# Expert FFN routing: spare rows for empty slot lanes, their blanking in the first phase, and the shape of the gather source

A Trainium2 kernel in raw Bass, reviewed for correctness before it was run.

## The reference

~~~python
import numpy as np
import jax
import jax.numpy as jnp
def _softmax(x, axis=-1):
    return jax.nn.softmax(x, axis=axis)
def _gelu(x):
    return jax.nn.gelu(x, approximate=True)
def _silu(x):
    return jax.nn.silu(x)
def _sigmoid(x):
    return jax.nn.sigmoid(x)
def _layernorm(x, axis=-1, eps=1e-05):
    m = jnp.mean(x, axis=axis, keepdims=True)
    v = jnp.var(x, axis=axis, keepdims=True)
    return (x - m) / jnp.sqrt(v + eps)
def _scatter_add(tgt, idx, src, axis=0):
    return tgt.at[idx].add(src)
def _segment_sum(src, seg, n):
    return jax.ops.segment_sum(src, seg, n)
kernel_name = 'mk_decoder_preln_d1_seqx_r4_8d1f09'
def setup_inputs(seed: int=0):
    np.random.seed(seed)
    _w = jnp.asarray
    def _rec_inputs():
        import jax
        import jax.numpy as jnp
        _rk = jax.random.key(seed)
        x = -0.0003929 + 0.9999 * jax.random.normal(jax.random.fold_in(_rk, 1), (32, 112, 512), jnp.float32)
        _lenS = 112 - jax.random.randint(jax.random.fold_in(_rk, 7), (32,), 0, max(1, 112 // 4) + 1, jnp.int32)
        _lenS2 = 375 - jax.random.randint(jax.random.fold_in(_rk, 8), (32,), 0, max(1, 375 // 4) + 1, jnp.int32)
        _ctx_1024P = jax.random.normal(jax.random.fold_in(_rk, 11), (32, 16, 256), jnp.float32)
        _ctx_1024c = jax.random.dirichlet(jax.random.fold_in(_rk, 511), 0.3 * jnp.ones((16,), jnp.float32), (32, 375))
        _ctx_1024t = jnp.einsum('bsk,bkd->bsd', _ctx_1024c, _ctx_1024P)
        _ctx_1024t = _ctx_1024t * jax.lax.rsqrt(jnp.mean(jnp.square(_ctx_1024t)) + 1e-12) * 0.953939
        ctx_1024 = -0.000494167 + 1.00018 * (_ctx_1024t + 0.3 * jax.random.normal(jax.random.fold_in(_rk, 611), (32, 375, 256), jnp.float32))
        _validS = jnp.arange(112)[None, :] < _lenS[:, None]
        _validS2 = jnp.arange(375)[None, :] < _lenS2[:, None]
        _causal = jnp.tril(jnp.ones((112, 112), dtype=bool))
        mask_BxS2_bf1 = jnp.ones((32, 375), dtype=bool)
        return (x, ctx_1024, mask_BxS2_bf1)
    x, ctx_1024, mask_BxS2_bf1 = _rec_inputs()
    def _L0_attn_setup():
        import jax, jax.numpy as jnp
        import numpy as np
        EMBED_DIM = 512
        NUM_HEADS = 16
        HEAD_DIM = EMBED_DIM // NUM_HEADS
        NUM_KV_GROUPS = 2
        WINDOW = 64
        KV_DIM = NUM_KV_GROUPS * HEAD_DIM
        key = jax.random.key(seed)
        ks = jax.random.split(key, 9)
        B, L, C = (2, 1024, EMBED_DIM)
        s = 1.0 / np.sqrt(C)
        return {'x': jax.random.normal(ks[0], (B, L, C), dtype=jnp.float32), 'Wq': jax.random.normal(ks[1], (C, C), dtype=jnp.float32) * s, 'bq': jnp.zeros((C,), dtype=jnp.float32), 'Wk': jax.random.normal(ks[2], (C, KV_DIM), dtype=jnp.float32) * s, 'bk': jnp.zeros((KV_DIM,), dtype=jnp.float32), 'Wv': jax.random.normal(ks[3], (C, KV_DIM), dtype=jnp.float32) * s, 'bv': jnp.zeros((KV_DIM,), dtype=jnp.float32), 'Wo': jax.random.normal(ks[4], (C, C), dtype=jnp.float32) * s, 'bo': jnp.zeros((C,), dtype=jnp.float32)}
    _L0_attn_all = _L0_attn_setup()
    _L0_attn_in = {k: v for k, v in _L0_attn_all.items() if k in ('Wq', 'bq', 'Wk', 'bk', 'Wv', 'bv', 'Wo', 'bo')}
    del _L0_attn_all
    def _L0_xattn_setup():
        import jax, jax.numpy as jnp
        import numpy as np
        N_HEADS = 16
        N_KV_HEADS = 8
        HEAD_DIM = 128
        D_TEXT = 512
        D_VISION = 256
        GROUPS = N_HEADS // N_KV_HEADS
        key = jax.random.key(seed)
        ks = jax.random.split(key, 6)
        B, T_text, T_vis = (4, 512, 144)
        text_hidden = jax.random.normal(ks[0], (B, T_text, D_TEXT), dtype=jnp.float32)
        vision_tokens = jax.random.normal(ks[1], (B, T_vis, D_VISION), dtype=jnp.float32)
        vision_mask = jnp.ones((B, T_vis), dtype=bool)
        s = 0.02
        Wq = jax.random.normal(ks[2], (D_TEXT, N_HEADS * HEAD_DIM), dtype=jnp.float32) * s
        Wk = jax.random.normal(ks[3], (D_VISION, N_KV_HEADS * HEAD_DIM), dtype=jnp.float32) * s
        Wv = jax.random.normal(ks[4], (D_VISION, N_KV_HEADS * HEAD_DIM), dtype=jnp.float32) * s
        Wo = jax.random.normal(ks[5], (N_HEADS * HEAD_DIM, D_TEXT), dtype=jnp.float32) * s
        return {'text_hidden': text_hidden, 'vision_tokens': vision_tokens, 'vision_mask': vision_mask, 'Wq': Wq, 'Wk': Wk, 'Wv': Wv, 'Wo': Wo}
    _L0_xattn_all = _L0_xattn_setup()
    _L0_xattn_in = {k: v for k, v in _L0_xattn_all.items() if k in ('Wq', 'Wk', 'Wv', 'Wo')}
    del _L0_xattn_all
    def _L0_ffn_setup():
        import jax, jax.numpy as jnp
        import numpy as np
        B, S, H, E = (4, 512, 512, 8)
        key = jax.random.key(seed)
        k_x, k_wg, k_w, k_b = jax.random.split(key, 4)
        x = jax.random.normal(k_x, (B, S, H), dtype=jnp.float32)
        wg = jax.random.normal(k_wg, (H, E), dtype=jnp.float32) * (1.0 / np.sqrt(H))
        W = jax.random.normal(k_w, (E, H, H), dtype=jnp.float32) * (1.0 / np.sqrt(H))
        b = jax.random.normal(k_b, (E, H), dtype=jnp.float32) * 0.01
        return {'x': x, 'wg': wg, 'W': W, 'b': b}
    _L0_ffn_all = _L0_ffn_setup()
    _L0_ffn_in = {k: v for k, v in _L0_ffn_all.items() if k in ('wg', 'W', 'b')}
    del _L0_ffn_all
    return {'x': x, 'ctx_1024': ctx_1024, 'mask_BxS2_bf1': mask_BxS2_bf1, 'L0_attn_Wq': _L0_attn_in['Wq'], 'L0_attn_bq': _L0_attn_in['bq'], 'L0_attn_Wk': _L0_attn_in['Wk'], 'L0_attn_bk': _L0_attn_in['bk'], 'L0_attn_Wv': _L0_attn_in['Wv'], 'L0_attn_bv': _L0_attn_in['bv'], 'L0_attn_Wo': _L0_attn_in['Wo'], 'L0_attn_bo': _L0_attn_in['bo'], 'L0_xattn_Wq': _L0_xattn_in['Wq'], 'L0_xattn_Wk': _L0_xattn_in['Wk'], 'L0_xattn_Wv': _L0_xattn_in['Wv'], 'L0_xattn_Wo': _L0_xattn_in['Wo'], 'L0_ffn_wg': _L0_ffn_in['wg'], 'L0_ffn_W': _L0_ffn_in['W'], 'L0_ffn_b': _L0_ffn_in['b']}
def reference(x, ctx_1024, mask_BxS2_bf1, L0_attn_Wq, L0_attn_bq, L0_attn_Wk, L0_attn_bk, L0_attn_Wv, L0_attn_bv, L0_attn_Wo, L0_attn_bo, L0_xattn_Wq, L0_xattn_Wk, L0_xattn_Wv, L0_xattn_Wo, L0_ffn_wg, L0_ffn_W, L0_ffn_b):
    import jax
    import jax.numpy as jnp
    def _L0_attn_ref(x, Wq, bq, Wk, bk, Wv, bv, Wo, bo):
        import jax, jax.numpy as jnp
        import numpy as np
        EMBED_DIM = 512
        NUM_HEADS = 16
        HEAD_DIM = EMBED_DIM // NUM_HEADS
        NUM_KV_GROUPS = 2
        WINDOW = 64
        KV_DIM = NUM_KV_GROUPS * HEAD_DIM
        B, L, C = x.shape
        W = WINDOW
        H, G, D = (NUM_HEADS, NUM_KV_GROUPS, HEAD_DIM)
        R = H // G
        pad_l = (W - L % W) % W
        xp = jnp.pad(x, ((0, 0), (0, pad_l), (0, 0)))
        Lp = xp.shape[1]
        q = (xp @ Wq + bq).reshape(B, Lp, H, D).transpose(0, 2, 1, 3)
        k = (xp @ Wk + bk).reshape(B, Lp, G, D).transpose(0, 2, 1, 3)
        v = (xp @ Wv + bv).reshape(B, Lp, G, D).transpose(0, 2, 1, 3)
        num_windows = (Lp - W) // (W // 2) + 1
        starts = jnp.arange(num_windows) * (W // 2)
        idx = starts[:, None] + jnp.arange(W)
        qw = q[:, :, idx, :]
        kw = k[:, :, idx, :]
        vw = v[:, :, idx, :]
        qg = qw.reshape(B, R, G, num_windows, W, D)
        scale = 1.0 / np.sqrt(D)
        scores = jnp.einsum('brgnqd,bgnkd->brgnqk', qg, kw) * scale
        attn = jax.nn.softmax(scores, axis=-1)
        og = jnp.einsum('brgnqk,bgnkd->brgnqd', attn, vw)
        o = og.reshape(B, H, num_windows, W, D)
        o = o.transpose(0, 2, 3, 1, 4).reshape(B, num_windows * W, H * D)
        o = o[:, :L, :]
        return o @ Wo + bo
    def _L0_xattn_ref(text_hidden, vision_tokens, vision_mask, Wq, Wk, Wv, Wo):
        import jax, jax.numpy as jnp
        import numpy as np
        N_HEADS = 16
        N_KV_HEADS = 8
        HEAD_DIM = 128
        D_TEXT = 512
        D_VISION = 256
        GROUPS = N_HEADS // N_KV_HEADS
        B, T_text, _ = text_hidden.shape
        T_vis = vision_tokens.shape[1]
        scale = jnp.float32(np.sqrt(HEAD_DIM))
        q = (text_hidden @ Wq).reshape(B, T_text, N_HEADS, HEAD_DIM).transpose(0, 2, 1, 3)
        k = (vision_tokens @ Wk).reshape(B, T_vis, N_KV_HEADS, HEAD_DIM).transpose(0, 2, 1, 3)
        v = (vision_tokens @ Wv).reshape(B, T_vis, N_KV_HEADS, HEAD_DIM).transpose(0, 2, 1, 3)
        k = jnp.repeat(k, GROUPS, axis=1)
        v = jnp.repeat(v, GROUPS, axis=1)
        scores = jnp.einsum('bhtd,bhsd->bhts', q, k) / scale
        mask = vision_mask[:, None, None, :]
        scores = jnp.where(mask, scores, -jnp.inf)
        attn = jax.nn.softmax(scores, axis=-1)
        attn = jnp.nan_to_num(attn, nan=0.0)
        out = jnp.einsum('bhts,bhsd->bhtd', attn, v)
        out = out.transpose(0, 2, 1, 3).reshape(B, T_text, N_HEADS * HEAD_DIM)
        return out @ Wo
    def _L0_ffn_ref(x, wg, W, b):
        import jax, jax.numpy as jnp
        import numpy as np
        B, S, H, E = (4, 512, 512, 8)
        Bv, Sv, Hv = x.shape
        Ev = W.shape[0]
        xt = x.reshape(-1, Hv)
        logits = xt @ wg
        probs = jax.nn.softmax(logits, axis=-1)
        idx = jnp.argmax(probs, axis=-1)
        gate = jnp.take_along_axis(probs, idx[:, None], axis=1)
        onehot = jax.nn.one_hot(idx, Ev, dtype=x.dtype)
        expert_out = jnp.einsum('nh,eoh->neo', xt, W) + b[None, :, :]
        combine = onehot * gate
        out = jnp.einsum('ne,neo->no', combine, expert_out)
        return out.reshape(Bv, Sv, Hv)
    x = x + _L0_attn_ref(_layernorm(x, axis=-1), L0_attn_Wq, L0_attn_bq, L0_attn_Wk, L0_attn_bk, L0_attn_Wv, L0_attn_bv, L0_attn_Wo, L0_attn_bo)
    x = x + _L0_xattn_ref(_layernorm(x, axis=-1), ctx_1024, mask_BxS2_bf1, L0_xattn_Wq, L0_xattn_Wk, L0_xattn_Wv, L0_xattn_Wo)
    x = x + _L0_ffn_ref(_layernorm(x, axis=-1), L0_ffn_wg, L0_ffn_W, L0_ffn_b)
    return x
_drawn_inputs = setup_inputs
def setup_inputs(seed=0):
    import zlib
    import numpy as np
    out = dict(_drawn_inputs(seed))
    spreads = {'L0_attn_bq': (0.0, 0.1),
     'L0_attn_bk': (0.0, 0.8),
     'L0_attn_bv': (0.0, 0.1),
     'L0_attn_bo': (0.0, 0.1)}
    factors = {'L0_xattn_Wq': 2.68, 'L0_ffn_b': 8.0}
    for name, (base, spread) in spreads.items():
        noise = np.random.default_rng([zlib.crc32(name.encode()), seed]).standard_normal(out[name].shape)
        drawn = base * np.exp(spread * noise) if base else spread * noise
        out[name] = jnp.asarray(drawn.astype(out[name].dtype))
    for name, factor in factors.items():
        out[name] = (out[name] * factor).astype(out[name].dtype)
    return out
~~~

## The kernel before

This version failed with a data race:

~~~text
RaceCondition: Single-core race (core 0)
WRITE(out_0_dram) without proper synchronization with prior op WRITE(out_0_dram) that updates m_out_done3 to 16, but this WRITE only waited on m_out_done3 >= 0 since its last clear or decrement (640 increments before that are not counted). Both are SDMA packets (numbered per (queue, engine) ring, over the whole run, in the order their producers registered them): prior is packet #14 on SWDGE queue 0 (qPoolDynamic) engine 11; current is packet #20 on SWDGE queue 0 (qPoolDynamic) engine 11: same ring (engine 11), but no packet from #14 up to (not including) #20 carries DMB or WB, and a bit on the [cut]
Prior Instruction I-33940 :  PL DMACopy out=[dt.float32@out_0_dram_set:[[512, 4096], [1, 512]]] in=[dt.float32@m_y_set+1536:[[2048, 128], [1, 512]], dt.uint32@m_index_set+3:[[35, 128], [1, 1]], R[Pool_last_index_33938]] queue=qPoolDynamic mode=Copy oob_is_err=True cce_op=AluOpType.bypass single_packet=False ant_dge_precooked=False  update:S[m_out_done3]+=16
Current Instruction I-33961 :  PL DMACopy out=[dt.float32@out_0_dram_set:[[512, 4096], [1, 512]]] in=[dt.float32@m_y_set+1024:[[2048, 128], [1, 512]], dt.uint32@m_index_set+6:[[35, 128], [1, 1]], R[Pool_last_index_33959]] queue=qPoolDynamic mode=Copy oob_is_err=True cce_op=AluOpType.bypass single_packet=False ant_dge_precooked=False  update:S[m_out_done2]+=16
~~~

Parts that the change does not touch are left out, as marked.

~~~python
from contextlib import ExitStack, contextmanager
import numpy as np
import concourse.bass as bass
from concourse import mybir
F32 = mybir.dt.float32
F32R = mybir.dt.float32r
I32 = mybir.dt.int32
U32 = mybir.dt.uint32
ALU = mybir.AluOpType
ACT = mybir.ActivationFunctionType
AX = mybir.AxisListType
P = 128
HI, LO = 0, 1
PASSES = ((HI, HI), (HI, LO), (LO, HI))
NEG = 1.0e30
class Turn:
    def __init__(self, at, reg=None):
        self.at, self.reg = at, reg
    def count(self, per, more):
        if self.reg is None:
            return self.at * per + more
        return self.reg * per + (self.at * per + more)
    def before(self):
        return Turn(self.at - 1, self.reg)
def make_identity(pool, tile, done):
    pool.memset(tile, 0.0).then_inc(done, 1)
    pool.wait_ge(done, 1)
    pool.affine_select(out=tile, in_=tile, compare_op=ALU.not_equal, fill=1.0, base=0,
                       pattern=[[-1, tile.shape[-1]]], channel_multiplier=1).then_inc(done, 1)
@contextmanager
def semaphores(nc, phase):
    used = []
    def sem(name):
        used.append(nc.alloc_semaphore(name=f"{phase}_{name}"))
# ... lines 35 to 38 left out
class Fills:
# ... lines 40 to 69 left out
    def bank(self, turn, fill):
        base = self.before(Turn(1) if turn.reg is not None else turn)
        return (base + self.flat(self.which(turn)).index(fill)) % self.banks
    def free(self, turn, fill):
        if turn.reg is None and self.until(turn, fill) <= self.banks:
            return 0
        return self.until(turn, fill) - self.banks
def window_attention(nc, B, T, x, Wq, bq, Wk, bk, Wv, bv, Wo, bo, x1, h2T, blanks, rest, copies):
    C = x.shape[2]
    KC = C // P
    WIN, D = 64, 32
    HEADS = C // D
    R0, R1 = WIN, T - WIN
    QT, KT = WIN // 2 + R1, WIN // 2 + WIN
    TB = 4
    TURNS = B // TB
    SCALE = float(1.0 / np.sqrt(D))
    EPS = 1e-5
    KQ = [("K", 0)] + [("Q", m) for m in range(KC)]
    HEAD = [[("N", s) for s in range(TB)] + KQ]
    FULL = [
# ... lines 91 to 95 left out
    FIRST = [[f for f in fs if not (f[0] == "A" and s < 1 or f[0] == "O" and s < 2 or f[0] == "M" and s < 3)]
             for s, fs in enumerate(FULL)]
    LAST = [[f for f in fs if f[0] not in "NKQ"] for fs in FULL]
    TAIL = [[("O", 0), ("A", 0), ("M", 0)], [("O", 1), ("M", 1)], [("M", 2)]]
    fills = Fills(HEAD, FIRST, FULL, LAST, TAIL, TURNS, 4)
    AHEAD = [([0], [1]), ([2], []), ([3], []), ([], [])]
    HALVED = "KQVWANM"
    def back(turn, s, n):
        return (turn, s - n) if s >= n else (turn.before(), s - n + TB)
    with ExitStack() as stack:
        def sb(name, shape, dt=F32):
            return stack.enter_context(nc.sbuf_tensor(f"w_{name}", shape, dt))
# ... lines 108 to 135 left out
        R = blanks.shape[1]
        mark = sb("mark", [1, 1])
        blank = sb("blank", [P, R])
        mv1, mv2 = sb("mv1", [T, 2, 2]), sb("mv2", [T, 2, 2])
        rs1, rs2 = sb("rs1", [T, 2, 1]), sb("rs2", [T, 2, 1])
        nb1, nb2 = sb("nb1", [T, 2, 1]), sb("nb2", [T, 2, 1])
        def bank(name):
            return stack.enter_context(nc.psum_tensor(f"w_{name}", [P, 512], F32))
# ... lines 144 to 150 left out
        xr_in = [sem(f"xr_in{s}") for s in range(TB)]
        blank_made, blank_out = sem("blank_made"), sem("blank_out")
        copied = [sem(f"copied{n}") for n in range(len(copies))]
        x1_out = [sem(f"x1_out{s}") for s in range(TB)]
# ... lines 155 to 171 left out
        N_KV = 2
        rooms = [stage[:, 0, :], stage[:, 1, :], h2[:].rearrange("t n c -> t (n c)"),
                 probs[:].rearrange("t u h k -> t (u h k)")]
        ROOMS = len(rooms)
# ... lines 176 to 178 left out
        KQ_PLAN = 3
        with nc.Block() as block:
            loop = TURNS - 2
            @block.sync
            def _(sp):
# ... lines 184 to 213 left out
                        .then_inc(b_in, 16)
                for e in range(2):
                    sp.dma_start(bks[e * kv:(e + 1) * kv, :], bk.rearrange("(p a) -> p a", a=1)).then_inc(b_in, 16)
                    sp.dma_start(bvs[e * kv:(e + 1) * kv, :], bv.rearrange("(p a) -> p a", a=1)).then_inc(b_in, 16)
                sp.dma_start(bos[:], bo.rearrange("(a n) -> a n", a=1).to_broadcast([T, C])).then_inc(b_in, 16)
                for n, what in enumerate(plan[ROOMS:], ROOMS):
                    sp.wait_ge(w_lo, n - ROOMS + 1)
                    load_w(n, what)
                def store_x1(turn, s, at, f):
                    n = turn.count(TB, s)
                    n = sp.snap(n) if turn.reg is not None else n
                    sp.wait_ge(fill_done, fills.until(at, f))
                    sp.nop(nofuse=True)
                    sp.dma_start(x1[bass.ds(n, 1)].rearrange("a t c -> (a t) c"), xr[:, s, :]).then_inc(x1_out[s], 16)
                def store_h2(turn, s, at, f):
                    t = turn.count(TB * T, (s - 1) * T)
                    t = sp.snap(t) if turn.reg is not None else t
                    sp.wait_ge(fill_done, fills.until(at, f))
                    sp.nop(nofuse=True)
                    sp.dma_start(h2T[:, :, bass.ds(t, 2 * T)].rearrange("c p t -> p c t"), hs[:, s // 2]) \
                        .then_inc(h2_out[s // 2], 16)
                def stores(turn, s, fs):
                    for f in fs:
                        if f[0] == "O":
                            store_x1(*back(turn, s, 2), turn, f)
                        if f[0] == "M" and (s - 3) % 2:
                            store_h2(*back(turn, s, 3), turn, f)
                def turn_of(turn, last=False):
                    for s, fs in enumerate(fills.lists[fills.which(turn)]):
                        if s == 0 and not last:
                            for n in range(TB):
                                load_xa(Turn(turn.at + 1, turn.reg), n, turn.count(TB, n + 1))
                        load_xr(turn, s)
                        stores(turn, s, fs)
                sp.wait_ge(blank_made, 1)
                turn_of(Turn(0))
                with sp.Fori(0, loop) as j:
                    turn_of(Turn(1, j))
                sp.dma_start(blanks, blank[:]).then_inc(blank_out, 16)
                for n in range(rest.shape[0] // P):
                    sp.dma_start(rest[n * P:(n + 1) * P, :], blank[:, 0:C]).then_inc(blank_out, 16)
                turn_of(Turn(TURNS - 1), last=True)
                for s, fs in enumerate(TAIL):
                    stores(Turn(TURNS), s, fs)
                sp.wait_ge(blank_out, 16 * (1 + rest.shape[0] // P))
                for done in copied:
                    sp.wait_ge(done, 16)
                for s in range(TB):
                    sp.wait_ge(x1_out[s], 16 * TURNS)
                for s in range(2):
                    sp.wait_ge(h2_out[s], 16 * TURNS)
            B_ALL = 16 * (KC + 5)
            @block.gpsimd
            def _(pool):
                make_identity(pool, ident[:], ident_done)
                pool.wait_ge(power_ready, 1)
                def factors(turn, s, mv, rs, nb, mv_ready, ve_ready, pw_ready, rs_ready):
                    par = s % 2
                    pool.wait_ge(mv_ready, turn.count(TB, s + 1))
                    pool.nop(nofuse=True)
                    pool.tensor_scalar(rs[:, par, :], mv[:, par, 1:2], EPS, None, ALU.add).then_inc(ve_ready, 1)
                    pool.wait_ge(ve_ready, turn.count(TB, s + 1))
                    pool.nop(nofuse=True)
                    pool.tensor_tensor(rs[:, par, :], rs[:, par, :], power[0:T, :], ALU.pow).then_inc(pw_ready, 1)
                    pool.wait_ge(pw_ready, turn.count(TB, s + 1))
                    pool.nop(nofuse=True)
                    pool.tensor_scalar(nb[:, par, :], mv[:, par, 0:1], rs[:, par, :], -1.0, ALU.mult, ALU.mult) \
                        .then_inc(rs_ready, 1)
                def factors1(turn, s):
                    factors(turn, s, mv1, rs1, nb1, mv1_ready, ve1_ready, pw1_ready, rs1_ready)
                def factors2(turn, s):
                    factors(turn, s, mv2, rs2, nb2, mv2_ready, ve2_ready, pw2_ready, rs2_ready)
                def add_bias(turn, s):
                    pool.wait_ge(xr_in[s], turn.count(16, 16))
                    pool.nop(nofuse=True)
                    pool.tensor_tensor(xr[:, s, :], xr[:, s, :], bos[:], ALU.add).then_inc(biased, 1)
                def normalise(turn, s):
                    for u in range(2):
                        pool.wait_ge(inv_ready, turn.count(8, 2 * s + u + 1))
                        pool.nop(nofuse=True)
                        pool.tensor_tensor(probs[0:T, u], probs[0:T, u],
                                           inv[:, u, :].unsqueeze(2).to_broadcast([T, HEADS // 2, WIN]),
                                           ALU.mult).then_inc(normed, 1)
                def turn_of(turn, last=False):
                    first = turn.reg is None and turn.at == 0
# ... lines 299 to 314 left out
                for a in (HI, LO):
                    pool.memset(vd[:, a].bitcast(F32), 0.0).then_inc(zeroed, 1)
                pool.memset(blank[:], 0.0).then_inc(blank_made, 1)
                pool.wait_ge(b_in, B_ALL)
                turn_of(Turn(0))
# ... lines 320 to 688 left out
def cross_attention(nc, B, T, S, h2T, ctx, mask, Wq, Wk, Wv, Wo, wg, base, mid, result, room):
    D = 128
    C = h2T.shape[0] * P
    KC = C // P
    CD = ctx.shape[2]
    CC = CD // P
    G = 4
    H = 2 * G
    E = wg.shape[1]
    EPS = 1e-5
    R = result.shape[1]
    MEAN, RSTD, GATE = range(C, C + 3)
    HALVES = 2
    SE = S + S % 2
    CHUNKS = [(k, min(P, SE - k)) for k in range(0, SE, P)]
    NKC = len(CHUNKS)
    WIDE = NKC * P
    T2 = 2 * T
    QUAD = 4
    VRING = NKC + 1
    T4 = QUAD * T
    NB = HALVES * B
    STEPS = NB * G
    TILES = B * T // P
    RING = 3 * P
    SCALE = float(1.0 / np.sqrt(D))
# ... lines 715 to 719 left out
    TILE_OF = {last_batch(n) + 1: n for n in range(HALVES * TILES)}
# ... lines 721 to 749 left out
    ROWS_AT = {2: [(0, 3)], 3: [(3, 4)], 4: [(4, 7)], 5: [(7, H)]}
# ... lines 751 to 760 left out
    HEAD = [("C", 0, 0), ("C", 0, 1)] + [("K", 0, g) for g in range(G)] + [("Q", 0, h) for h in range(H)] + \
           [("C", 1, 0), ("C", 1, 1), ("V", 0, 0)]
    TAIL = range(STEPS, STEPS + 7)
    ORDER = HEAD + [f for i in range(STEPS) for f in early_fills(i) + late_fills(i)] + \
            [f for i in TAIL for f in after(i)]
    PLACE = {f: n for n, f in enumerate(ORDER)}
    assert len(PLACE) == len(ORDER) and sum(f[0] == "L" for f in ORDER) == TILES
    HALVED = {f: n for n, f in enumerate(f for f in ORDER if f[0] not in "RL")}
    BANKS = 2
# ... lines 770 to 779 left out
    PIECES = {"k": G, "v": CC, "q": KC, "o": H // 2}
    FIRST_SPLITS = [("k", 0, n) for n in range(G)], [("q", 0, n) for n in range(KC)], [("v", 0, n) for n in range(CC)]
# ... lines 782 to 794 left out
    SPLITS = [p for ps in FIRST_SPLITS for p in ps] + [p for i in range(STEPS) for p in splits_at(i)]
    SPLIT_NO = {p: n for n, p in enumerate(SPLITS)}
# ... lines 797 to 804 left out
    ctxs = nc.dram_tensor("x_ctxs", [B, P, 2 * CC * SE], F32, kind="Internal").ap()
    with ExitStack() as stack:
        def sb(name, shape, dt=F32):
            return stack.enter_context(nc.sbuf_tensor(f"x_{name}", shape, dt))
# ... lines 809 to 819 left out
        wgs = room[:, C + TILES * E:C + TILES * E + KC * E].rearrange("p (c e) -> p c e", e=E)
        assert C + TILES * E + KC * E <= room.shape[1] and NKC * CD <= room.shape[1]
        ctxT = sb("ctxT", [P, 2, 2, CC, SE], F32R)
        kT = sb("kT", [P, 2, G, SE], F32R)
# ... lines 824 to 839 left out
        def bank(name):
            return stack.enter_context(nc.psum_tensor(f"x_{name}", [P, 512], F32))
# ... lines 842 to 894 left out
        with nc.Block() as block:
            @block.sync
            def _(sp):
# ... lines 898 to 926 left out
                def load_base(tile):
                    if tile >= 2:
                        sp.wait_ge(stored[tile % 2], 16 * (tile // 2))
                    if tile >= TILES:
                        sp.wait_ge(stored[tile % 2], 16 * ((tile - TILES) // 2 + 1))
                    sp.dma_start(sums[:, tile % 2, 0:C], tile_rows(base if tile < TILES else mid, tile)) \
                        .then_inc(base_in[tile % 2], 16)
                def store(tile):
# ... lines 935 to 1002 left out
            def _(pool):
# ... lines 1004 to 1011 left out
                for i in range(STEPS):
                    for h in range(2):
                        n = 2 * i + h
                        m = n % 4
                        pool.wait_ge(masked, n + 1)
                        pool.tensor_scalar(bias[:, m:m + 1], top[:, m:m + 1], -0.1 * NEG, -SCALE, ALU.max, ALU.mult) \
                            .then_inc(bias_ready, 1)
                    for h in range(2):
# ... lines 1020 to 1022 left out
                        pool.tensor_scalar(probs[0:T, m, 0:SE], probs[0:T, m, 0:SE], inv[:, m:m + 1], None,
                                           ALU.mult).then_inc(normed, 1)
                    for t in tiles_at(i):
                        rstd(t)
# ... lines 1027 to 1118 left out
            def _(dve):
# ... lines 1120 to 1137 left out
                def normal(t):
# ... lines 1139 to 1142 left out
                    dve.tensor_scalar(hn, row[:, 0:C], row[:, MEAN:MEAN + 1], row[:, RSTD:RSTD + 1],
                                      ALU.subtract, ALU.mult).then_inc(hn_ready, 1)
                def keep_logits(t):
                    dve.wait_ge(fill_ready, until(("L", t, 0)))
# ... lines 1147 to 1151 left out
                    dve.wait_ge(top_ready, t + 1)
                    dve.tensor_scalar(less[:, 1:2], less[:, 0:1], -1.0, None, ALU.mult).then_inc(less_ready, 1)
                def gate(t):
                    g = sums[:, t % 2, GATE:GATE + 1]
# ... lines 1156 to 1171 left out
                def mask_row(b):
                    dve.wait_ge(mask_in, 16 * (b + 1))
                    dve.tensor_scalar(mrow[:, b % 2, 0:S], mraw[:], -1.0, NEG, ALU.add, ALU.mult) \
                        .then_inc(mrow_ready, 1)
                    dve.wait_ge(mrow_ready, b + 1)
# ... lines 1177 to 1399 left out
def expert_ffn(nc, B, T, C, x2r, logits, W, b, out):
    N = B * T
    R = x2r.shape[1]
    MEAN, RSTD, GATE = range(C, C + 3)
    KC = C // P
    E = W.shape[0]
    TILES = N // P
    SLOTS = TILES + E - 1
    BF16 = mybir.dt.bfloat16
    U = 8
    Y = 4
    with ExitStack() as stack:
        def sb(name, shape, dt=F32):
            return stack.enter_context(nc.sbuf_tensor(f"m_{name}", shape, dt))
        def bank(name):
            return stack.enter_context(nc.psum_tensor(f"m_{name}", [P, 512], F32))
        sem = stack.enter_context(semaphores(nc, "m"))
        wT = sb("wT", [P, 2, KC, E, C], F32R)
        wn = sb("wn", [P, 4, C])
        bias = sb("bias", [P, E, C])
        rows = sb("rows", [P, U, R])
        h = sb("h", [P, 2, C])
        rT = sb("rT", [P, 2, 2, KC, P], F32R)
        y = sb("y", [P, Y, C])
        ident = sb("ident", [P, P])
        owner = sb("owner", [P, SLOTS], I32)
        index = sb("index", [P, SLOTS], U32)
        order = sb("order", [P, TILES, E])
        before = sb("before", [P, TILES, E])
        like = sb("like", [P, TILES, E])
        places = sb("places", [P, TILES, E])
        best = sb("best", [P, TILES])
        chosen = sb("chosen", [P, TILES, E], BF16)
        slotf = sb("slotf", [P, 2, TILES])
        number = sb("number", [P, 2, 1, E])
        start = sb("start", [P, E])
        ownerf = sb("ownerf", [P, SLOTS])
        steps = sb("steps", [P, SLOTS, E])
        ends = sb("ends", [P, SLOTS, E])
        lower = sb("lower", [P, P], BF16)
        ones = sb("ones", [P, P], BF16)
        lane = sb("lane", [P, P])
        kinds = sb("kinds", [P, SLOTS])
        tile1 = sb("tile1", [P, TILES])
        own = sb("own", [P, 2])
        found = sb("found", [P, 4, SLOTS])
        at_lane = y[:].rearrange("p a c -> p (a c)").bitcast(BF16)[:, 0:TILES * P].rearrange("p (t s) -> p t s", t=TILES)
        at_tile = h[:].rearrange("p a c -> p (a c)").bitcast(BF16)[:, 0:TILES * 2 * SLOTS] \
            .rearrange("p (t a k) -> p t a k", t=TILES, a=2)
        assert TILES * P <= 2 * Y * C and TILES * 2 * SLOTS <= 4 * C
        ps_t = [bank(f"t{n}") for n in range(2)]
        ps_y = [bank(f"y{n}") for n in range(2)]
        ps_r = [bank(f"r{n}") for n in range(2)]
        ps_i = bank("i")
        ps_w = ps_t + ps_y
        UNITS = E * KC
        const_done, tri_done, iota_done = sem("const"), sem("tri"), sem("iota")
        w_in = [sem(f"w_in{n}") for n in range(4)]
        w_ready, w_hi, w_lo = sem("w_ready"), sem("w_hi"), sem("w_lo")
        chain, chosen_ready, ranked = sem("chain"), sem("chosen"), sem("ranked")
        lanes_ready, inverted, index_ready, owner_ready = sem("lanes"), sem("inverted"), sem("index"), sem("owner")
        bias_in = sem("bias_in")
        rows_in = [sem(f"rows_in{n}") for n in range(U)]
        out_done = [sem(f"out_done{n}") for n in range(Y)]
        h_ready, rT_ready, rT_hi, rT_lo = sem("h_ready"), sem("rT_ready"), sem("rT_hi"), sem("rT_lo")
        y_ps, y_biased, y_ready = sem("y_ps"), sem("y_biased"), sem("y_ready")
        def transposed(u, a):
            e, o = divmod(u, KC)
            return wT[:, a, :, e, o * P:(o + 1) * P]
        def w_bank(u):
            return ps_w[u % 4][:].rearrange("p (c t) -> p c t", c=KC)
        with nc.Block() as block:
            @block.sync
            def _(sp):
                for u in range(UNITS):
                    e, o = divmod(u, KC)
                    if u >= 4:
                        sp.wait_ge(w_ready, u - 3)
                    sp.dma_start(wn[:, u % 4, :], W[e, o * P:(o + 1) * P, :]).then_inc(w_in[u % 4], 16)
                sp.dma_start(bias[:].rearrange("p e o -> p (e o)"),
                             b.rearrange("e o -> (e o)").rearrange("(a n) -> a n", a=1)
                             .to_broadcast([P, E * C])).then_inc(bias_in, 16)
            @block.gpsimd
            def _(pool):
                pool.memset(ones[:], 1.0).then_inc(tri_done, 1)
                pool.iota(order[:].rearrange("p t e -> p (t e)"), pattern=[[0, TILES], [1, E]], base=0,
                          channel_multiplier=0, allow_small_or_imprecise_dtypes=True).then_inc(iota_done, 1)
                pool.wait_ge(tri_done, 1)
                pool.affine_select(out=lower[:], in_=ones[:], compare_op=ALU.is_gt, fill=0.0, base=0,
                                   pattern=[[1, P]], channel_multiplier=-1).then_inc(tri_done, 1)
                make_identity(pool, ident[:], const_done)
                pool.iota(lane[:], pattern=[[1, P]], base=0, channel_multiplier=0,
                          allow_small_or_imprecise_dtypes=True).then_inc(iota_done, 1)
                pool.iota(kinds[:], pattern=[[1, SLOTS]], base=0, channel_multiplier=0,
                          allow_small_or_imprecise_dtypes=True).then_inc(iota_done, 1)
                pool.iota(tile1[:], pattern=[[1, TILES]], base=1, channel_multiplier=0,
                          allow_small_or_imprecise_dtypes=True).then_inc(iota_done, 1)
                pool.iota(own[:, 0:1], pattern=[[0, 1]], base=0, channel_multiplier=1,
                          allow_small_or_imprecise_dtypes=True).then_inc(iota_done, 1)
                pool.iota(own[:, 1:2], pattern=[[0, 1]], base=N + P, channel_multiplier=1,
                          allow_small_or_imprecise_dtypes=True).then_inc(iota_done, 1)
                pool.iota(steps[:].rearrange("p t e -> p (t e)"), pattern=[[1, SLOTS], [0, E]], base=0,
                          channel_multiplier=0, allow_small_or_imprecise_dtypes=True).then_inc(iota_done, 1)
                def gather(k):
                    pool.indirect_dma_start(out=rows[:, k % U, :], out_offset=None, in_=x2r,
                                            in_offset=bass.IndirectOffsetOnAxis(ap=index[:, k:k + 1], axis=0)) \
                        .then_inc(rows_in[k % U], 16)
                pool.wait_ge(index_ready, 1)
                for k in range(U):
                    gather(k)
                for k in range(SLOTS):
                    pool.wait_ge(y_ready, k + 1)
                    pool.indirect_dma_start(out=out, out_offset=bass.IndirectOffsetOnAxis(ap=index[:, k:k + 1], axis=0),
                                            in_=y[:, k % Y, :], in_offset=None).then_inc(out_done[k % Y], 16)
                    if k + U < SLOTS:
                        gather(k + U)
                for n in range(Y):
                    pool.wait_ge(out_done[n], 16 * len(range(n, SLOTS, Y)))
            @block.scalar
            def _(act):
                for u in range(UNITS):
                    act.wait_ge(w_ready, u + 1)
                    act.activation(transposed(u, HI), w_bank(u), ACT.Copy).then_inc(w_hi, 1)
                for k in range(SLOTS):
                    act.wait_ge(rT_ready, k + 1)
                    if k >= 2:
                        act.wait_ge(y_ps, k - 1)
                    act.activation(rT[:, k % 2, HI], ps_t[k % 2][:].rearrange("p (c t) -> p c t", c=KC), ACT.Copy) \
                        .then_inc(rT_hi, 1)
            @block.vector
            def _(dve):
                count = [0]
                def link(ins):
                    count[0] += 1
                    ins.then_inc(chain, 1)
                    dve.wait_ge(chain, count[0])
                def over_e(a):
                    return a.unsqueeze(2).to_broadcast([P, a.shape[1], E])
                def over_t(a, n):
                    return a.unsqueeze(1).to_broadcast([P, n, E])
# ... lines 1540 to 1550 left out
                link(dve.tensor_reduce(best[:], logits, AX.X, ALU.max))
                link(dve.tensor_tensor(like[:], logits, over_e(best[:]), ALU.is_equal))
                dve.wait_ge(iota_done, 1)
                link(dve.scalar_tensor_tensor(out=places[:], in0=like[:], scalar=-float(E), in1=order[:],
                                              op0=ALU.mult, op1=ALU.add))
                link(dve.tensor_reduce(best[:], places[:], AX.X, ALU.min))
                dve.tensor_tensor(chosen[:], places[:], over_e(best[:]), ALU.is_equal).then_inc(chosen_ready, 1)
                link(dve.tensor_tensor(like[:], places[:], over_e(best[:]), ALU.is_equal))
                dve.wait_ge(ranked, 1)
                inside, each = (ps_r[k][:, 0:TILES * E].rearrange("p (t e) -> p t e", e=E) for k in range(2))
                link(dve.tensor_copy(before[:], each))
                upto = running_sum(before[:], order[:], TILES)
                tiles = number[:, 0].rearrange("p a e -> p (a e)")
                link(dve.tensor_scalar(tiles, upto[:, TILES - 1, :], 1.0 / P, 0.5 - 0.5 / P, ALU.mult, ALU.add))
                link(dve.tensor_scalar(tiles, tiles, 8388608.0, None, ALU.add))
                link(dve.tensor_scalar(tiles, tiles, -8388608.0, None, ALU.add))
                link(dve.tensor_copy(start[:], tiles))
                past = running_sum(start[:], number[:, 1].rearrange("p a e -> p (a e)"), E)
                first = ownerf[:, 0:E]
                dve.tensor_tensor(first, past, tiles, ALU.subtract)
                link(dve.tensor_tensor(places[:], inside, upto, ALU.add))
                link(dve.tensor_tensor(places[:], places[:], each, ALU.subtract))
                link(dve.scalar_tensor_tensor(out=places[:], in0=over_t(first, TILES), scalar=float(P),
                                              in1=places[:], op0=ALU.mult, op1=ALU.add))
                link(dve.tensor_tensor(places[:], places[:], like[:], ALU.mult))
                link(dve.tensor_reduce(best[:], places[:], AX.X, ALU.add))
                in_tile, of_tile = slotf[:, 0], slotf[:, 1]
                link(dve.tensor_scalar(of_tile, best[:], 1.0 / P, 0.5 / P - 0.5, ALU.mult, ALU.add))
                link(dve.tensor_scalar(of_tile, of_tile, 8388608.0, None, ALU.add))
                link(dve.tensor_scalar(of_tile, of_tile, -8388608.0, None, ALU.add))
                link(dve.scalar_tensor_tensor(out=in_tile, in0=of_tile, scalar=-float(P), in1=best[:],
                                              op0=ALU.mult, op1=ALU.add))
                dve.wait_ge(iota_done, 6)
                link(dve.tensor_tensor(at_tile[:, :, 1, :], kinds[:].unsqueeze(1).to_broadcast([P, TILES, SLOTS]),
                                       of_tile.unsqueeze(2).to_broadcast([P, TILES, SLOTS]), ALU.is_equal))
                dve.tensor_tensor(at_tile[:, :, 0, :], at_tile[:, :, 1, :],
                                  tile1[:].unsqueeze(2).to_broadcast([P, TILES, SLOTS]), ALU.mult)
                link(dve.tensor_scalar(at_tile[:, :, 1, :], at_tile[:, :, 1, :], own[:, 0:1], None, ALU.mult))
                for t in range(TILES):
                    dve.tensor_scalar(at_lane[:, t, :], lane[:], in_tile[:, t:t + 1], None, ALU.is_equal) \
                        .then_inc(lanes_ready, 1)
                dve.wait_ge(iota_done, 7)
                link(dve.tensor_tensor(ends[:], steps[:], over_t(past, SLOTS), ALU.is_ge))
                link(dve.tensor_reduce(ownerf[:], ends[:], AX.X, ALU.add))
                link(dve.tensor_scalar(ownerf[:], ownerf[:], float(E - 1), None, ALU.min))
                dve.tensor_copy(owner[:], ownerf[:]).then_inc(owner_ready, 1)
                dve.wait_ge(inverted, 1)
                a, b_ = ps_i[:, 0:SLOTS], ps_i[:, SLOTS:2 * SLOTS]
                dve.tensor_scalar(found[:, 0, :], a, 0.0, own[:, 1:2], ALU.is_equal, ALU.mult)
                dve.tensor_scalar(found[:, 1, :], a, float(P), -float(P), ALU.mult, ALU.add)
                link(dve.tensor_copy(found[:, 2, :], b_))
                link(dve.tensor_tensor(found[:, 0, :], found[:, 0, :], found[:, 1, :], ALU.add))
                link(dve.tensor_tensor(found[:, 0, :], found[:, 0, :], found[:, 2, :], ALU.add))
                dve.tensor_copy(index[:], found[:, 0, :]).then_inc(index_ready, 1)
                for u in range(UNITS):
                    low_w(u)
                def normal(k):
                    dve.wait_ge(rows_in[k % U], 16 * (k // U + 1))
                    if k >= 2:
                        dve.wait_ge(rT_ready, k - 1)
                    dve.tensor_scalar(h[:, k % 2, :], rows[:, k % U, 0:C], rows[:, k % U, MEAN:MEAN + 1],
                                      rows[:, k % U, RSTD:RSTD + 1], ALU.subtract, ALU.mult).then_inc(h_ready, 1)
                def copy_rT(k):
                    dve.wait_ge(rT_hi, k + 1)
                    dve.tensor_tensor(rT[:, k % 2, LO], ps_t[k % 2][:].rearrange("p (c t) -> p c t", c=KC),
                                      rT[:, k % 2, HI].bitcast(F32), ALU.subtract).then_inc(rT_lo, 1)
                def finish(k):
                    e = dve.value_load(owner[0:1, k:k + 1], min_val=0, max_val=E - 1)
                    dve.wait_ge(y_ps, k + 1)
                    if k >= Y:
                        dve.wait_ge(out_done[k % Y], 16 * (k // Y))
                    dve.tensor_tensor(y[:, k % Y, :], ps_y[k % 2][:],
                                      bias[:, bass.ds(e, 1), :].rearrange("p a o -> p (a o)"), ALU.add) \
                        .then_inc(y_biased, 1)
                    dve.wait_ge(y_biased, k + 1)
                    dve.scalar_tensor_tensor(out=y[:, k % Y, :], in0=y[:, k % Y, :], scalar=rows[:, k % U, GATE:GATE + 1],
                                             in1=rows[:, k % U, 0:C], op0=ALU.mult, op1=ALU.add).then_inc(y_ready, 1)
                normal(0)
                normal(1)
                copy_rT(0)
                dve.wait_ge(owner_ready, 1)
                dve.wait_ge(bias_in, 16)
                for k in range(SLOTS):
                    if k + 2 < SLOTS:
                        normal(k + 2)
                    if k + 1 < SLOTS:
                        copy_rT(k + 1)
                    finish(k)
            @block.tensor
            def _(pe):
# ... lines 1641 to 1655 left out
                for t in range(TILES):
                    pe.wait_ge(lanes_ready, t + 1)
                    last = pe.matmul(ps_i[:, 0:2 * SLOTS], at_lane[:, t, :], at_tile[:, t].rearrange("p a k -> p (a k)"),
                                     start=t == 0, stop=t == TILES - 1)
                last.then_inc(inverted, 1)
                for u in range(4, UNITS):
                    transpose_w(u)
                def transpose(k):
                    pe.wait_ge(h_ready, k + 1)
                    pe.wait_ge(w_lo, UNITS)
                    if k >= 2:
                        pe.wait_ge(rT_lo, k - 1)
                    for c in range(KC):
                        last = pe.transpose(ps_t[k % 2][:, c * P:(c + 1) * P], h[:, k % 2, c * P:(c + 1) * P], ident[:])
                    last.then_inc(rT_ready, 1)
                def product(k):
                    e = pe.value_load(owner[0:1, k:k + 1], min_val=0, max_val=E - 1)
                    pe.wait_ge(rT_lo, k + 1)
                    if k >= 2:
                        pe.wait_ge(y_biased, k - 1)
                    jobs = [(a, b_, c) for c in range(KC) for a, b_ in PASSES]
                    for m, (a, b_, c) in enumerate(jobs):
                        last = pe.matmul(ps_y[k % 2][:], rT[:, k % 2, a, c, :],
                                         wT[:, b_, c, bass.ds(e, 1), :].rearrange("p a o -> p (a o)"),
                                         start=m == 0, stop=m == len(jobs) - 1)
                    last.then_inc(y_ps, 1)
                pe.wait_ge(owner_ready, 1)
                transpose(0)
                for k in range(SLOTS):
                    if k + 1 < SLOTS:
                        transpose(k + 1)
                    product(k)
def decoder_block(nc, x, ctx_1024, mask, attn_Wq, attn_bq, attn_Wk, attn_bk, attn_Wv, attn_bv, attn_Wo, attn_bo,
                  xattn_Wq, xattn_Wk, xattn_Wv, xattn_Wo, ffn_wg, ffn_W, ffn_b, out):
    B, T, C = x.shape
    S = ctx_1024.shape[1]
    E = ffn_W.shape[0]
    N = B * T
    def scratch(name, shape):
        return nc.dram_tensor(name, shape, F32, kind="Internal").ap()
    x1 = scratch("x1", [B, T, C])
    h2T = scratch("h2T", [C // P, P, N])
    x1_half = scratch("x1_half", [B, T, C])
    x2r = scratch("x2r", [N + P, C + 3])
    own, copies = [], []
    for name, w in (("wq", xattn_Wq), ("wk", xattn_Wk), ("wv", xattn_Wv), ("wo", xattn_Wo)):
        own.append(scratch(f"own_{name}", list(w.shape)))
        copies.append((own[-1], w))
    window_attention(nc, B, T, x, attn_Wq, attn_bq, attn_Wk, attn_bk, attn_Wv, attn_bv, attn_Wo, attn_bo, x1, h2T,
                     x2r[N:], out[N:], copies)
    with nc.sbuf_tensor("room", [P, C + N // P * E + C // P * E], F32) as room:
        cross_attention(nc, B, T, S, h2T, ctx_1024, mask, *own, ffn_wg, x1, x1_half, x2r, room)
        logits = room[:, C:C + N // P * E].rearrange("p (t e) -> p t e", e=E)
        expert_ffn(nc, B, T, C, x2r, logits, ffn_W, ffn_b, out)
_INS = ['x', 'ctx_1024', 'mask_BxS2_bf1', 'L0_attn_Wq', 'L0_attn_bq', 'L0_attn_Wk', 'L0_attn_bk', 'L0_attn_Wv',
        'L0_attn_bv', 'L0_attn_Wo', 'L0_attn_bo', 'L0_xattn_Wq', 'L0_xattn_Wk', 'L0_xattn_Wv', 'L0_xattn_Wo',
        'L0_ffn_wg', 'L0_ffn_W', 'L0_ffn_b']
_OUTS = [((32 * 112 + 4 * P, 512), 'float32')]
def kernel(**inputs):
    import numpy as _np
    import concourse.bacc as _bacc
    from concourse import mybir as _mybir
    from concourse.bass_utils import run_bass_kernel_spmd as _run
    nc = _bacc.Bacc("TRN2", target_bir_lowering=False, num_devices=1)
    arrays, args = {}, []
    for name in _INS:
        a = _np.ascontiguousarray(inputs[name])
        arrays[f"in_{name}_dram"] = a
        args.append(nc.dram_tensor(f"in_{name}_dram", a.shape, _mybir.dt.from_np(a.dtype), kind="ExternalInput").ap())
    for i, (shape, dtype) in enumerate(_OUTS):
        dt = _mybir.dt.from_np(_np.dtype(dtype))
        args.append(nc.dram_tensor(f"out_{i}_dram", shape, dt, kind="ExternalOutput").ap())
    decoder_block(nc, *args)
    r = _run(nc, [arrays], core_ids=[0])
    got = tuple(r.results[0][f"out_{i}_dram"] for i in range(len(_OUTS)))
    B, T, C = inputs['x'].shape
    return got[0][:B * T].reshape(B, T, C)
~~~

## The change

Tokens are sorted into 35 slots of 128 lanes, each slot owned by one expert. Lanes without a token gather a blank row and scatter to a spare output row. The change gives each of the four `y` buffers its own 128 spare rows, so slots whose scatters may be in flight together no longer write the same DRAM rows. The scratch `x2r` grows to the height of `out`, all four spare blocks are blanked in both tensors, and an iota table `spare` supplies the row numbers by slot.

~~~diff
--- before.py
+++ after.py
@@ -248,15 +248,15 @@
                 sp.wait_ge(blank_made, 1)
                 turn_of(Turn(0))
                 with sp.Fori(0, loop) as j:
                     turn_of(Turn(1, j))
-                sp.dma_start(blanks, blank[:]).then_inc(blank_out, 16)
                 for n in range(rest.shape[0] // P):
+                    sp.dma_start(blanks[n * P:(n + 1) * P, :], blank[:]).then_inc(blank_out, 16)
                     sp.dma_start(rest[n * P:(n + 1) * P, :], blank[:, 0:C]).then_inc(blank_out, 16)
                 turn_of(Turn(TURNS - 1), last=True)
                 for s, fs in enumerate(TAIL):
                     stores(Turn(TURNS), s, fs)
-                sp.wait_ge(blank_out, 16 * (1 + rest.shape[0] // P))
+                sp.wait_ge(blank_out, 32 * (rest.shape[0] // P))
                 for done in copied:
                     sp.wait_ge(done, 16)
                 for s in range(TB):
                     sp.wait_ge(x1_out[s], 16 * TURNS)
@@ -1440,9 +1440,10 @@
         ones = sb("ones", [P, P], BF16)
         lane = sb("lane", [P, P])
         kinds = sb("kinds", [P, SLOTS])
         tile1 = sb("tile1", [P, TILES])
-        own = sb("own", [P, 2])
+        own = sb("own", [P, 1])
+        spare = sb("spare", [P, (SLOTS + Y - 1) // Y * Y])
         found = sb("found", [P, 4, SLOTS])
         at_lane = y[:].rearrange("p a c -> p (a c)").bitcast(BF16)[:, 0:TILES * P].rearrange("p (t s) -> p t s", t=TILES)
         at_tile = h[:].rearrange("p a c -> p (a c)").bitcast(BF16)[:, 0:TILES * 2 * SLOTS] \
             .rearrange("p (t a k) -> p t a k", t=TILES, a=2)
@@ -1495,9 +1496,9 @@
                 pool.iota(tile1[:], pattern=[[1, TILES]], base=1, channel_multiplier=0,
                           allow_small_or_imprecise_dtypes=True).then_inc(iota_done, 1)
                 pool.iota(own[:, 0:1], pattern=[[0, 1]], base=0, channel_multiplier=1,
                           allow_small_or_imprecise_dtypes=True).then_inc(iota_done, 1)
-                pool.iota(own[:, 1:2], pattern=[[0, 1]], base=N + P, channel_multiplier=1,
+                pool.iota(spare[:], pattern=[[0, (SLOTS + Y - 1) // Y], [P, Y]], base=N + P, channel_multiplier=1,
                           allow_small_or_imprecise_dtypes=True).then_inc(iota_done, 1)
                 pool.iota(steps[:].rearrange("p t e -> p (t e)"), pattern=[[1, SLOTS], [0, E]], base=0,
                           channel_multiplier=0, allow_small_or_imprecise_dtypes=True).then_inc(iota_done, 1)
                 def gather(k):
@@ -1595,9 +1596,10 @@
                 link(dve.tensor_scalar(ownerf[:], ownerf[:], float(E - 1), None, ALU.min))
                 dve.tensor_copy(owner[:], ownerf[:]).then_inc(owner_ready, 1)
                 dve.wait_ge(inverted, 1)
                 a, b_ = ps_i[:, 0:SLOTS], ps_i[:, SLOTS:2 * SLOTS]
-                dve.tensor_scalar(found[:, 0, :], a, 0.0, own[:, 1:2], ALU.is_equal, ALU.mult)
+                dve.scalar_tensor_tensor(out=found[:, 0, :], in0=a, scalar=0.0, in1=spare[:, 0:SLOTS],
+                                         op0=ALU.is_equal, op1=ALU.mult)
                 dve.tensor_scalar(found[:, 1, :], a, float(P), -float(P), ALU.mult, ALU.add)
                 link(dve.tensor_copy(found[:, 2, :], b_))
                 link(dve.tensor_tensor(found[:, 0, :], found[:, 0, :], found[:, 1, :], ALU.add))
                 link(dve.tensor_tensor(found[:, 0, :], found[:, 0, :], found[:, 2, :], ALU.add))
@@ -1695,9 +1697,9 @@
         return nc.dram_tensor(name, shape, F32, kind="Internal").ap()
     x1 = scratch("x1", [B, T, C])
     h2T = scratch("h2T", [C // P, P, N])
     x1_half = scratch("x1_half", [B, T, C])
-    x2r = scratch("x2r", [N + P, C + 3])
+    x2r = scratch("x2r", [out.shape[0], C + 3])
     own, copies = [], []
     for name, w in (("wq", xattn_Wq), ("wk", xattn_Wk), ("wv", xattn_Wv), ("wo", xattn_Wo)):
         own.append(scratch(f"own_{name}", list(w.shape)))
         copies.append((own[-1], w))
~~~

## The check

The check is the build for the chip, then a run in the instruction-level simulator with its race detector on. The run must end, and the outputs must be finite and agree with the reference within bounds. The ways it can end:

A. it passes
B. a data race: two accesses to the same memory (SBUF, PSUM or DRAM) that nothing orders, a PSUM bank conflict among them
C. a semaphore race: a wait that different increments can meet, or an increment or clear that is not ordered with a wait and can change what the wait sees
D. deadlock or hang: instructions wait on each other for ever, whether the build finds the cycle, the simulator stops, or the run times out
E. NaN or inf turns up in an output or on the way
F. wrong values: finite, but they differ from the reference by more than the check allows
G. a read of memory that was never written or still holds another tile's data, or an access out of bounds
H. the build refuses the kernel: no space, an operand or instruction that the hardware rules do not allow, or a check of the builder such as low-precision accumulation
I. the chip stops the program with an error

## The review, before the run

**Scatter against scatter.** N = 3584, TILES = 28, SLOTS = 35, Y = 4. For an empty lane, `a` = 0, so the index is 3712 + 128·(k%4) + p − 128 = 3584 + 128·(k%4) + p.
- Slots 3 and 6, the reported pair, now write different blocks.
- Slots k and k+4 share a block. Scatter k+4 waits on `y_ready`, which DVE raises only after `dve.wait_ge(out_done[k % Y], 16 * (k // Y))`. Each semaphore has one scatter in flight, so the count is exact.
- Rows within one DMA differ by p. This race is closed.

**Bounds and unwritten reads.** The largest index is 3584 + 384 + 127 = 4095, and both `x2r` and `out` have 4096 rows. Four DMAs blank all 512 spare rows of `x2r`. Blank rows carry zero mean, rstd and gate, so they give finite zeros.

**blank_out.** Eight DMAs of 16 make 128, and the wait is 32·4 = 128. `blank_made` is waited on before them. Safe.

**iota_done.** The order is still order, lane, kinds, tile1, own, spare, steps. Waits at 6 and 7 still cover their readers. The pattern 9×4 = 36 matches `spare`, and 4223 is exact in fp32.

**New DVE instruction.** `scalar_tensor_tensor` computes (a == 0)·spare with one PSUM input and one SBUF input, both [128, 35]. The later link orders it before its reader. Safe.

**Space.** The FFN phase with `room` takes about 205 KB per partition of roughly 213 KB usable. `spare` adds 144 bytes.

**Steady state.** The `rows`, `h`, `rT`, `ps_t`, `ps_y` and `y` rings are guarded by `y_ready`, `rT_ready`, `y_ps`, `rT_lo`, `y_biased` and `out_done`. The earlier run reached slot 6, so every ring had already wrapped. No wait cycle was found.

**Slot arithmetic, which that run never had compared with the reference.** `lower` is strict (j > p), so `best` is a zero-based place. The first token of the first non-empty expert has `best` = 0. Then:
- `dve.tensor_scalar(of_tile, best[:], 1.0 / P, 0.5 / P - 0.5, ...)` gives −0.49609 for `best` = 0.
- Adding 8388608.0 = 2^23 gives 8388607.5039. Below 2^23 the fp32 spacing is 0.5, not 1, so this rounds to 8388607.5.
- Subtracting 2^23 leaves `of_tile` = −0.5, not 0.

For `best` = 31 the value is −0.2539, which also becomes −0.5. For `best` = 32 it is −0.2461, which rounds to 0. For later tiles the sum lies above 2^23 and rounds correctly. The `tiles` count uses the same trick but is always positive, so it is right.

For these 32 tokens, `kinds == of_tile` holds for no slot, so their `at_tile` rows are all zero. The inversion sees `a` = 0 in lanes 0..31 of slot 0. Those lanes then get spare rows 3584..3615.

The 32 tokens are therefore neither gathered nor scattered. Nothing else shown writes `out` below row N: `rest` is `out[N:]`. Their output rows stay unwritten, and the simulator fills unwritten memory with NaN. If the output buffer started as zeros, the result would be wrong values instead.

The earlier race report does not contradict this. Empty lanes 0..31 of slot 0 need not overlap the empty tail of slot 3, and slot 6 is ordered after slot 0 through `out_done`.

**Least trust:** the two `of_tile` lines that add and subtract 8388608.0. A constant of 1.5·2^23 would keep negative inputs in the binade whose spacing is 1.

Chances: A 9%, B 4%, C 1%, D 1%, E 64%, F 15%, G 4%, H 1%, I 1%.

Forecast: E.

## The result

The version produced NaN or inf.

~~~text
output 0 (32, 112, 512): relative error nan (under 2e-2 is asked for); farthest at (0, 0, 0): nan for -2.333371877670288; 16384 of 1835008 elements are not finite
~~~

## The repair

A later version passed the same check. Against the failing version:

~~~diff
--- before.py
+++ after.py
@@ -1571,20 +1571,20 @@
                 dve.tensor_tensor(first, past, tiles, ALU.subtract)
                 link(dve.tensor_tensor(places[:], inside, upto, ALU.add))
                 link(dve.tensor_tensor(places[:], places[:], each, ALU.subtract))
                 link(dve.scalar_tensor_tensor(out=places[:], in0=over_t(first, TILES), scalar=float(P),
                                               in1=places[:], op0=ALU.mult, op1=ALU.add))
                 link(dve.tensor_tensor(places[:], places[:], like[:], ALU.mult))
                 link(dve.tensor_reduce(best[:], places[:], AX.X, ALU.add))
                 in_tile, of_tile = slotf[:, 0], slotf[:, 1]
                 link(dve.tensor_scalar(of_tile, best[:], 1.0 / P, 0.5 / P - 0.5, ALU.mult, ALU.add))
-                link(dve.tensor_scalar(of_tile, of_tile, 8388608.0, None, ALU.add))
-                link(dve.tensor_scalar(of_tile, of_tile, -8388608.0, None, ALU.add))
+                link(dve.tensor_scalar(of_tile, of_tile, 12582912.0, None, ALU.add))
+                link(dve.tensor_scalar(of_tile, of_tile, -12582912.0, None, ALU.add))
                 link(dve.scalar_tensor_tensor(out=in_tile, in0=of_tile, scalar=-float(P), in1=best[:],
                                               op0=ALU.mult, op1=ALU.add))
                 dve.wait_ge(iota_done, 6)
                 link(dve.tensor_tensor(at_tile[:, :, 1, :], kinds[:].unsqueeze(1).to_broadcast([P, TILES, SLOTS]),
                                        of_tile.unsqueeze(2).to_broadcast([P, TILES, SLOTS]), ALU.is_equal))
                 dve.tensor_tensor(at_tile[:, :, 0, :], at_tile[:, :, 1, :],
                                   tile1[:].unsqueeze(2).to_broadcast([P, TILES, SLOTS]), ALU.mult)
                 link(dve.tensor_scalar(at_tile[:, :, 1, :], at_tile[:, :, 1, :], own[:, 0:1], None, ALU.mult))
                 for t in range(TILES):
~~~

## Why

**The fault** lies in slot arithmetic that the change does not touch. Each token gets a place `best` in the sorted order, and its slot number should be floor(`best`/128). The kernel computes it by rounding:

- `link(dve.tensor_scalar(of_tile, best[:], 1.0 / P, 0.5 / P - 0.5, ALU.mult, ALU.add))`
- `link(dve.tensor_scalar(of_tile, of_tile, 8388608.0, None, ALU.add))`
- `link(dve.tensor_scalar(of_tile, of_tile, -8388608.0, None, ALU.add))`

Adding 2^23 = 8388608 rounds to an integer when the sum is at or above 2^23, where fp32 values are at least 1 apart. Just below 2^23 they are 0.5 apart. The first line gives a negative value for `best` 0 to 63, so those sums fall below 2^23.

- `best` = 0: −0.49609375. The sum 8388607.50390625 rounds to 8388607.5, so `of_tile` is −0.5.
- `best` = 31: −0.25390625. The sum 8388607.74609375 also rounds to 8388607.5.
- `best` = 32: −0.24609375. The sum 8388607.75390625 rounds to 8388608, so `of_tile` is 0, which is right.
- `best` = 64 and above: slot 0 gives positive values. Later slots keep the sum above 2^23.

So exactly the 32 tokens at places 0 to 31 get slot −0.5.

**From there to the message.** `kinds` holds the integers 0 to 34. The `ALU.is_equal` that fills `at_tile[:, :, 1, :]` is therefore zero for these tokens in every slot, and so is `at_tile[:, :, 0, :]`, the product with `tile1`. The matmuls into `ps_i` find no token for lanes 0 to 31 of slot 0. Those lanes take `a` = 0 and index 3584 + 128·0 + p, that is spare rows 3584 to 3615. The 32 tokens are neither gathered nor scattered.

Rows of `out` below N are written, in the code printed, only by the indirect scatter; `rest` is `out[N:]`. Their rows thus keep the simulator's NaN fill. 32 rows of 512 elements are 16384, the exact count in "16384 of 1835008 elements are not finite". The gathered spare rows were blanked, so they give finite zeros and are not the source.

**Why it appears now.** The same three lines stand in the earlier version. That run stopped at the scatter race, and its outputs were never compared. The change gives scatters that can be in flight together separate spare rows. The race did not come back and the run reached the comparison. The new `spare` table, the taller `x2r` and the blanking DMAs did not cause the NaN.

**The repair** replaces the constants with 12582912.0 and −12582912.0, which is 1.5·2^23. Values a little below and above it lie between 2^23 and 2^24, where the spacing is 1. Now −0.49609375 rounds to 12582912 and `of_tile` is 0. `in_tile` = `best` − 128·`of_tile` is then right too; before, it was `best` + 64 for the lost tokens. Every token reaches a slot and every output row is written. This cures the fault.

The diff shown has no other change. The `tiles` count keeps 8388608.0 rightly: its input is at least 0.5 − 0.5/128, so the sum never drops below 2^23.

**Not settled.** The message places a NaN at element (0, 0, 0) but does not list the 32 tokens. That they sit at places 0 to 31 rests on the arithmetic and the exact count. The matmuls that form `inside` and `each` are in lines left out.

## On a chip

It would do harm on a chip too: by the code, 32 tokens never reach a slot, so their output rows keep whatever the buffer held, finite or not. This rests on the code and on the Trainium skill's page "VectorE: DVE Perf Modes", which gives the Vector engine's arithmetic as fp32; the chip was not run.

## The review in hindsight

The review named the cause and the letter. The deciding step was to work the rounding trick at its lowest input: "Below 2^23 the fp32 spacing is 0.5, not 1, so this rounds to 8388607.5." It then found the boundary between `best` = 31 and 32 and so predicted 32 tokens, which the 16384 non-finite elements confirm.

Two further steps turned that into a forecast. It followed the empty match through `at_tile` to spare indices, and it asked who else writes `out` below row N. That separated NaN from finite wrong values. It also checked the second use of the constant, the `tiles` count, and cleared it because its input is always positive.

It suggested 1.5·2^23, which is the constant the repair uses. It also noted that the earlier run had stopped at a race, so the slot arithmetic had never been compared with the reference.

## What to carry to other kernels

When a kernel rounds by adding and subtracting a large fp32 constant, try the most negative input: with 2^23 a negative value drops into the range where the spacing is 0.5, while 1.5·2^23 keeps small values of either sign where it is 1. When a change removes a race that stopped the run, read the rest of the kernel as untested, since its outputs were never compared. For an output filled only by an indexed scatter, check that every row outside the spare ones receives exactly one index; here the lost rows showed as NaN in the simulator.
